# Attention layer followed by a mixture of routed and shared experts

A Trainium2 kernel in raw Bass, and a series of changes to it. Each change is traced through the code, then its result is given.

The kernel embeds tokens, applies multi-head attention, and then adds a top-4 routed mixture of experts and `SH` = 2 shared experts. The five engines run their own instruction streams, and semaphores written by hand order them around the eight banks of `ps`. A shared-expert chunk is `SH * FB` = 8 `up` matmuls into banks 0 to 3, 8 `gelu` activations from there into `act_t`, a `down` into bank 4 and a `mean` that empties bank 4. With 32 sequences and `CB` = 4 there are `NCH` = 8 chunks, counted by `f1_psum`, `f1_sb`, `f2_psum` and `shared_sb`. The routed tile loop gathers rows into `xg`, transposes them, and runs each tile through the expert weights copied to `w_t`, using banks 0 and 1 for the transposes, 2 and 3 for the up-projection and 4 and 5 for the down-projection.

## The inputs

The reference program's inputs, by name, type and shape:

~~~text
x: float32 [32, 125, 24]
L0_tok_W: float32 [128, 120]
L0_tok_b: float32 [128]
L0_tok_gamma: float32 [128]
L0_tok_beta: float32 [128]
L0_attn_Wq: float32 [128, 128]
L0_attn_bq: float32 [128]
L0_attn_Wk: float32 [128, 128]
L0_attn_bk: float32 [128]
L0_attn_Wv: float32 [128, 128]
L0_attn_bv: float32 [128]
L0_attn_Wo: float32 [128, 128]
L0_attn_bo: float32 [128]
L0_ffn_gate_w: float32 [16, 128]
L0_ffn_re_w1: float32 [16, 128, 512]
L0_ffn_re_b1: float32 [16, 512]
L0_ffn_re_w2: float32 [16, 512, 128]
L0_ffn_re_b2: float32 [16, 128]
L0_ffn_se_w1: float32 [2, 128, 512]
L0_ffn_se_b1: float32 [2, 512]
L0_ffn_se_w2: float32 [2, 512, 128]
L0_ffn_se_b2: float32 [2, 128]
~~~

## The kernel

This version passes the check below. Parts that the changes do not touch are left out, as marked.

~~~python
from contextlib import ExitStack
import concourse.bass as bass
from concourse import mybir
P = 128
F32 = mybir.dt.float32
ALU = mybir.AluOpType
ACT = mybir.ActivationFunctionType
AX = mybir.AxisListType
COLUMNS = [("tok_b", 1), ("tok_gamma", 1), ("tok_beta", 1), ("bk", 2), ("b1", 8), ("bv", 1)]
WIDE = [("wk", 256), ("wqv", 256), ("wo", 128), ("gate", 16), ("ident", 128), ("head_of", 16),
        ("before", 128), ("every", 128), ("before_e", 256), ("bq", 128), ("numbers", 136), ("item_no", 128),
        ("spare_no", 136), ("difference", 128)]
ROWS = [("bo", 128), ("ones", 128)]
def spans(groups):
    at, out = 0, {}
    for name, width in groups:
        out[name] = (at, at + width)
        at += width
    return out, at
def count(n, most):
    if isinstance(n, int):
        return None if n <= 0 else min(n, most)
    return n
def build(nc, xT, tok_w, columns, wide, rows, re_w1, re_w2, se_w1, se_w2, re_b2, se_b2, re_b1, out):
    D, B, T = xT.shape
    CTX = tok_w.shape[0] // D
    S = T - CTX + 1
    C = tok_w.shape[1]
    H, DH = 8, 16
    HP = 2 * DH
    G = H * HP // P
    E, _, F = re_w1.shape
    SH = se_w1.shape[0]
    EX = E + SH
    FB = F // P
    K = 4
    CB = 4
    NCH = B // CB
    QR = P // CB
    CW = CB * S
    N = B * S
    TS = P
    NT = (K * N + E * (TS - 1)) // TS
    WE = F + FB + FB * C
    U = 8
    PRE = 2
    MAGIC = 12582912.0
    BN_EPS = LN_EPS = 1e-5
    ATT_EPS = 1e-6
    col_at, col_n = spans(COLUMNS)
    wide_at, wide_n = spans(WIDE)
    row_at, row_n = spans(ROWS)
    with ExitStack() as ctx:
        def sb(name, shape):
            return ctx.enter_context(nc.sbuf_tensor(name, shape, F32))
        def sem(name):
            return ctx.enter_context(nc.semaphore(name))
        cols_sb = sb("cols_sb", [P, col_n])
        wide_sb = sb("wide_sb", [P, wide_n])
        rows_sb = sb("rows_sb", [1, row_n])
        tokw_sb = sb("tokw_sb", [CTX * D, C])
        w_all = sb("w_all", [P, E, WE])
        w1_sb = sb("w1_sb", [P, SH, F])
        w2_sb = sb("w2_sb", [P, SH, FB, C])
        xt_all = sb("xt_all", [P, B, S])
        store = sb("store", [P, B * C])
# ... lines 67 to 89 left out
        prob_t = w_flat[0:S, 16 * S:32 * S].rearrange("s (p h n t) -> s p h n t", p=2, h=2, n=4)
        hg_t = sb("hg_t", [P, 4, FB, TS])
        k_t = hg_t[:, :, :, :].rearrange("p n f t -> p (n f t)")[:, 0:4 * G * S].rearrange("p (n g s) -> p n g s", n=4, g=G)
        q_sb = sb("q_sb", [S, 2, H, DH])
# ... lines 94 to 106 left out
        BE = B * E
# ... lines 108 to 115 left out
        place = ctx.enter_context(nc.sbuf_tensor("place", [S, B, 8], mybir.dt.uint32))
# ... lines 117 to 123 left out
        comb_t = sb("comb_t", [P, 2, S])
        act_t = sb("act_t", [P, 2, FB, CW])
        total = sb("total", [S, E])
        tiles_of = sb("tiles_of", [S, E])
# ... lines 128 to 136 left out
        tile_u = ctx.enter_context(nc.sbuf_tensor("tile_u", [1, NT], mybir.dt.int32))
        item_of = sb("item_of", [P, NT])
        token_of = sb("token_of", [P, NT])
        item_u = ctx.enter_context(nc.sbuf_tensor("item_u", [P, NT], mybir.dt.uint32))
        token_u = ctx.enter_context(nc.sbuf_tensor("token_u", [P, NT], mybir.dt.uint32))
        b2_sb = h_flat[:, 0:CB * C].rearrange("p (n c) -> p n c", n=CB)
        row_sign = h_flat[0:S, 0:4 * TS].rearrange("s (n r) -> s n r", n=4)
        tile_hot = h_flat[0:S, 4 * TS:4 * TS + 4 * NT].rearrange("s (n t) -> s n t", n=4)
        xg = sb("xg", [P, U, C])
        xg_t = sb("xg_t", [P, 4, TS])
        yg = pad_v[:, 0:U * C].rearrange("p (n c) -> p n c", n=U)
        shared = x2_all
        back = w_flat[0:S, 0:8 * K * C].rearrange("s (n b k c) -> s n b k c", n=4, b=2, k=K)
        tokens = nc.dram_tensor("tokens", [N, C], F32, kind="Internal").ap()
        results = nc.dram_tensor("results", [1 + K * N + NT * TS, C], F32, kind="Internal").ap()
        ident = wide_sb[:, wide_at["ident"][0]:wide_at["ident"][1]]
        ident_s = ident[0:S, 0:S]
        wk = wide_sb[:, wide_at["wk"][0]:wide_at["wk"][1]].rearrange("p (g c) -> p g c", g=G)
        wqv = wide_sb[:, wide_at["wqv"][0]:wide_at["wqv"][1]]
# ... lines 156 to 168 left out
        def column(name, n=0):
            at = col_at[name][0] + n
            return cols_sb[:, at:at + 1]
        ps = ctx.enter_context(nc.psum_tensor("ps", [P, 8, 512], F32))
        M0, M1 = 6, 7
        LOW, HIGH = (0, 1, 2), (3,)
# ... lines 175 to 271 left out
        w_t_sb = sem("w_t_sb")
        xg_psum = sem("xg_psum")
        xg_sb = sem("xg_sb")
        up_psum = sem("up_psum")
        up_sb = sem("up_sb")
# ... lines 277 to 283 left out
        f1_psum = sem("f1_psum")
        f1_sb = sem("f1_sb")
        f2_psum = sem("f2_psum")
        shared_sb = sem("shared_sb")
        def after(eng, s, n, most=B, per=1):
            n = count(n, most)
            if n is not None:
                eng.wait_ge(s, n * per if per != 1 else n)
        def slots(eng, slot):
            lo = 4
            hi = B - 4
            for i in range(-4, lo):
                slot(i, i % 4)
            with eng.Fori(lo, hi - 3, 4) as i:
                for u in range(4):
                    slot(i + u, (lo + u) % 4)
            for i in range(hi, B + 1):
                slot(i, i % 4)
        def lives(b):
            return not isinstance(b, int) or 0 <= b < B
        def pairs(eng, step, lag, lo):
            for i in range(lo):
                step(i, i % 2)
            with eng.Fori(lo, B - 1, 2) as i:
                for u in range(2):
                    step(i + u, u)
            for i in range(B, B + lag):
                step(i, i % 2)
        def items(eng, step):
            for n in range(4):
                step(n, n)
            with eng.Fori(4, K * B - 4 - 19, 20) as n:
                for u in range(20):
                    step(n + u, u % 4)
            for n in range(K * B - 4, K * B):
                step(n, n % 4)
        def slots_of_tiles(eng, slot):
            lo = U
            hi = lo + (NT - 2 - lo) // U * U
            for i in range(-2, lo):
                slot(i, i % U)
            with eng.Fori(lo, hi - (U - 1), U) as i:
                for u in range(U):
                    slot(i + u, u)
            for i in range(hi, NT):
                slot(i, i % U)
        def rounds(t, r, first):
            return 16 * (t // U + first) if isinstance(t, int) else t * (16 // U) + (16 * first - 16 // U * r)
        def has(t):
            return not isinstance(t, int) or 0 <= t < NT
        block = ctx.enter_context(nc.Block())
        @block.sync
        def _(sp):
# ... lines 337 to 344 left out
            for e in range(0, E, 4):
                sp.dma_start(w_all[:, e:e + 4, 0:F], re_w1[e:e + 4].rearrange("e h f -> h e f")).then_inc(w_in, 16)
                for c in range(FB):
                    sp.dma_start(w_all[:, e:e + 4, F + FB + c * C:F + FB + (c + 1) * C],
                                 re_w2[e:e + 4, c * P:(c + 1) * P].rearrange("e p h -> p e h")).then_inc(w_in, 16)
            sp.dma_start(w_all[:, :, F:F + FB], re_b1).then_inc(w_in, 16)
            sp.dma_start(w1_sb[:, :, :], se_w1.rearrange("e h f -> h e f")).then_inc(w_in, 16)
            sp.dma_start(w2_sb[:, :, :, :].rearrange("p e c h -> p (e c) h"),
# ... lines 353 to 365 left out
            def fetch(m, r):
                after(sp, routed_added, 2 * m - 6)
                sp.dma_start(back[:, r, :, :, :], items_y[:, bass.ds(2 * m, 2), :, :]).then_inc(back_in[r], 16)
# ... lines 369 to 378 left out
        W_ALL = 16 * (E // 4 * (1 + FB) + 3)
        @block.gpsimd
        def _(pool):
# ... lines 382 to 384 left out
            nc.gpsimd.memset(v_pad[:, :, :, DH:DH + 1], 1.0).then_inc(pads_zero, 1)
            nc.gpsimd.memset(comb[:, :, :], 1.0 / SH).then_inc(pads_zero, 1)
            nc.gpsimd.memset(comb_b[:, :, :, :], 0.0).then_inc(pads_zero, 1)
            pool.wait_ge(bo_sb, 2)
            def residual(b, p):
                if lives(b):
                    pool.wait_ge(x_ln, b + 1)
                    nc.gpsimd.tensor_tensor(y_all[:, b, :], y_all[:, b, :], bo_all[:, :], ALU.add)\
                      .then_inc(bias_added, 1)
                if lives(b - 5):
                    pool.wait_ge(h2_sb, b - 4)
                    nc.gpsimd.tensor_copy(y_all[:, b - 5, :], h2[:, 1 - p, :]).then_inc(h2_kept, 1)
# ... lines 397 to 412 left out
            def load(t):
                if t >= U:
                    pool.wait_ge(xg_psum, t - U + 1)
                pool.indirect_dma_start(xg[:, t % U, :], None, tokens,
                                        bass.IndirectOffsetOnAxis(ap=token_u[:, t:t + 1], axis=0))\
                    .then_inc(xg_in[t % U], 16)
            def save(t):
                pool.wait_ge(yg_sb, t + 1)
                pool.indirect_dma_start(results, bass.IndirectOffsetOnAxis(ap=item_u[:, t:t + 1], axis=0),
                                        yg[:, t % U, :], None).then_inc(yg_out[t % U], 16)
# ... lines 423 to 428 left out
            nc.gpsimd.memset(b2_sb[:, :, :], 0.0).then_inc(b2_zero, 1)
        @block.tensor
        def _(pe):
            pe.wait_ge(tokw_in, 32)
            windows = frames.rearrange("p (b t) -> p b t", b=B)
            def tok_chunk(c, p):
                after(pe, tok_sb, c - 1, NCH)
                nc.tensor.matmul(ps[:, p, 0:CW], tokw_sb[:, :], windows[:, c * CB:(c + 1) * CB, 0:S],
                                 start=True, stop=True).then_inc(tok_psum, 1)
            for c in range(NCH):
# ... lines 439 to 442 left out
            for c in range(NCH):
                pe.wait_ge(yt_sb, c + 1)
                after(pe, y_sb, c - 1)
                for s in range(CB):
                    mm = nc.tensor.transpose(ps[0:S, 2 + c % 2, s * C:(s + 1) * C],
                                             yt[:, c % 2, s * S:(s + 1) * S], ident)
                mm.then_inc(y_psum, 1)
            nc.tensor.matmul(ps[0:1, M1, 0:C], column("bv"), wo, start=True, stop=False)
            nc.tensor.matmul(ps[0:1, M1, 0:C], ones[0:1, 0:1], bo, start=False, stop=True).then_inc(bo_psum, 1)
            pe.wait_ge(bo_sb, 1)
            nc.tensor.matmul(ps[0:S, M1, 0:C], ones, bo_v[:, :], start=True, stop=True).then_inc(bo_psum, 1)
            pe.wait_ge(bo_sb, 2)
            def slot(i, r):
                steady = not isinstance(i, int)
                def m0_free(x, k, q, o):
                    for s, n, per in ((x_t_sb, x, 1), (k_sb, k, G), (q_t_sb, q, 1), (o_t_sb, o, 1)):
                        if n is not None:
                            after(pe, s, n, per=per)
                def m1_free(qv, ks, o, pr):
                    for s, n, per in ((qv_sb, qv, 2), (ks_read, ks, 1), (o_sb, o, 1), (h2_sb, pr, 1)):
                        if n is not None:
                            after(pe, s, n, per=per)
                def scores(half):
# ... lines 466 to 471 left out
                    for j in (2 * half, 2 * half + 1):
                        for g in range(G):
                            rows_j = slice(HP * j, HP * j + HP)
                            mm = nc.tensor.matmul(ps[0:S, j, g * S:(g + 1) * S], q_t[rows_j, (r + 1) % 2, g, :],
                                                  k_t[rows_j, (r + 1) % 4, g, :], start=True, stop=True)
                    mm.then_inc(s_psum, 1)
                def turn_prob(half):
                    b = i
                    if not lives(b):
                        return
                    pe.wait_ge(s_exp, 2 * b + half + 1)
                    after(pe, o_low, b)
                    after(pe, o_high, b)
                    for n in range(4):
                        mm = nc.tensor.transpose(ps[0:S, 4 + half, n * S:(n + 1) * S],
                                                 prob[:, r % 2, half, n, :], ident_s)
                    mm.then_inc(p_t_psum, 1)
                def outputs(g):
                    b = i
                    if not lives(b):
                        return
                    pe.wait_ge(p_t_sb, 2 * b + 2)
                    probs = prob_t[:, r % 2, :, :, :].rearrange("s h (j g) t -> s g (h j) t", g=G)
                    mm = nc.tensor.matmul(ps[:, 4 + g, 0:4 * S],
                                          v_pad[:, r, 4 * g:4 * g + 4, :].rearrange("s h d -> s (h d)"),
                                          probs[:, g, :, :], start=True, stop=True)
                    if g == G - 1:
                        mm.then_inc(pv_psum, 1)
                scores(0)
                if lives(i + 2):
                    b = i + 2
                    after(pe, k_sb, b + 1, per=G)
                    m1_free(*((None, None, None, b - 3) if steady else (b, b, b - 3, b - 3)))
                    nc.tensor.matmul(ps[0:S, M1, 0:2 * C], xlnt[:, r % 2, :], wqv,
                                     start=True, stop=True).then_inc(qv_psum, 1)
                    for g in range(G):
                        mm = nc.tensor.matmul(ps[0:S, M1, 2 * C:2 * C + H], k_t[:, (r + 2) % 4, g, :],
                                              head_of[:, g, :], start=(g == 0), stop=(g == G - 1))
                    mm.then_inc(ks_psum, 1)
                turn_prob(0)
                if lives(i + 3):
                    b = i + 3
                    pe.wait_ge(x_ln, b + 1)
                    m0_free(*((None, None, None, b - 4) if steady else (b, b, b - 1, b - 4)))
                    nc.tensor.transpose(ps[:, M0, 0:S], xln[:, (r + 3) % 2, :], ident_s).then_inc(x_t_psum, 1)
                scores(1)
                turn_prob(1)
                if lives(i - 1):
# ... lines 520 to 523 left out
                    for g in range(G):
                        mm = nc.tensor.transpose(ps[0:S, M1, g * P:(g + 1) * P], o_pad[:, (r + 3) % 2, g, :], ident)
                    mm.then_inc(o_psum, 1)
                if lives(i + 3):
# ... lines 528 to 530 left out
                    for g in range(G):
                        mm = nc.tensor.matmul(ps[:, M0, g * S:(g + 1) * S], wk[:, g, :], xlnt[:, (r + 3) % 2, :],
                                              start=True, stop=True)
                    mm.then_inc(k_psum, 1)
                outputs(0)
                if lives(i + 2):
# ... lines 537 to 539 left out
                    for g in range(G):
                        mm = nc.tensor.transpose(ps[:, M0, g * S:(g + 1) * S],
                                                 qpad[:, r % 2, g * 4:(g + 1) * 4, :].rearrange("s h d -> s (h d)"),
                                                 ident_s)
                    mm.then_inc(q_t_psum, 1)
                if lives(i - 1):
                    b = i - 1
                    pe.wait_ge(o_sb, b + 1)
                    m0_free(*((None, None, None, None) if steady else (b + 5, b + 5, b + 3, b)))
                    nc.tensor.transpose(ps[:, M0, G * S:(G + 1) * S],
                                        onorm[:, (r + 3) % 2, :, :].rearrange("s h d -> s (h d)"),
                                        ident_s).then_inc(o_t_psum, 1)
                outputs(1)
                if lives(i - 1):
                    b = i - 1
                    pe.wait_ge(o_t_sb, b + 1)
                    m1_free(*((None, None, None, None) if steady else (b + 4, b + 4, b + 1, b)))
                    nc.tensor.matmul(ps[0:S, M1, 0:C], o_t[:, (r + 3) % 2, :], wo,
                                     start=True, stop=True).then_inc(pr_psum, 1)
            slots(pe, slot)
            def up(c, e, fb):
                after(pe, f1_sb, c * (SH * FB) + (e * FB + fb - FB + 1), 10 ** 6)
                nc.tensor.matmul(ps[:, fb, 0:CW], w1_sb[:, e, fb * P:(fb + 1) * P],
                                 xt_all[:, bass.ts(c, CB), :], start=True, stop=True).then_inc(f1_psum, 1)
            def down(c, of):
                for s in of:
                    for e in range(SH):
                        if s == 0:
                            if e == 0:
                                after(pe, shared_sb, c, 10 ** 6)
                            pe.wait_ge(f1_sb, c * (SH * FB) + (e + 1) * FB)
                        for fb in range(FB):
                            mm = nc.tensor.matmul(ps[0:S, 4, s * C:(s + 1) * C], act_t[:, e, fb, s * S:(s + 1) * S],
                                                  w2_sb[:, e, fb, :], start=(e == 0 and fb == 0),
                                                  stop=(e == SH - 1 and fb == FB - 1))
                if of[-1] == CB - 1:
                    mm.then_inc(f2_psum, 1)
            def chunk(c, between=None):
                for e in range(SH):
                    for fb in range(FB):
                        up(c, e, fb)
                if between is not None:
                    between()
                down(c, range(CB))
            for c in range(NCH + 1):
                if c < NCH:
# ... lines 586 to 588 left out
                    for s in range(CB):
                        mm = nc.tensor.transpose(ps[:, 6 + c % 2, s * S:(s + 1) * S], x2_all[:, c * CB + s, :],
                                                 ident_s)
                    mm.then_inc(x2t_psum, 1)
                if c > 0:
                    pe.wait_ge(x2t_sb, c)
                    after(pe, lg_sb, c - 2)
                    for s in range(CB):
                        mm = nc.tensor.matmul(ps[0:S, 5 - c % 2, s * E:(s + 1) * E], xt_all[:, (c - 1) * CB + s, :],
                                              gate_w, start=True, stop=True)
                    mm.then_inc(lg_psum, 1)
                    if c == 1:
                        pe.wait_ge(w_in, W_ALL)
                    up(0, (c - 1) // FB, (c - 1) % FB)
            pe.wait_ge(lg_sb, NCH)
            def ranks():
                pe.wait_ge(chosen_ok, NCH)
                flat = chosen[:, :, :].rearrange("s b e -> s (b e)")
                nc.tensor.matmul(ps[0:S, 7, 0:B * E], every, flat, start=True, stop=True).then_inc(ranks_psum, 1)
                nc.tensor.matmul(ps[0:S, 6, 0:B * E], before, flat, start=True, stop=True).then_inc(ranks_psum, 1)
            down(0, range(0, 2))
            ranks()
            down(0, range(2, CB))
            def item_step(n, p):
                pe.wait_ge(sign_sb, n + 1)
                pe.wait_ge(hot_sb, n + 1)
                start = isinstance(n, int) and n == 0
                stop = isinstance(n, int) and n == K * B - 1
                nc.tensor.matmul(ps[:, 5, 0:NT], row_sign[:, p, :], tile_hot[:, p, :],
                                 start=start, stop=stop).then_inc(items_psum, 1)
            items(pe, item_step)
            pe.wait_ge(sums_sb, 1)
            nc.tensor.matmul(ps[:, 7, 0:NT], difference, item_of[:, :], start=True, stop=True).then_inc(found_psum, 1)
            chunk(1)
            def slot(i, r):
                if has(i + 2):
                    t, q = i + 2, (r + 2) % U
                    pe.wait_ge(xg_in[q], rounds(t, q, 1))
                    after(pe, xg_sb, t - 1, NT)
                    nc.tensor.transpose(ps[:, q % 2, 0:TS], xg[:, q, :], ident).then_inc(xg_psum, 1)
                if has(i + 1):
                    t, q = i + 1, (r + 1) % U
                    pe.wait_ge(xg_sb, t + 1)
                    pe.wait_ge(w_t_sb, t + 1)
                    after(pe, up_sb, (t - 1), NT)
                    for fb in range(FB):
                        mm = nc.tensor.matmul(ps[:, 2 + q % 2, fb * TS:(fb + 1) * TS], w_t[:, q % 4, fb * P:(fb + 1) * P],
                                              xg_t[:, q % 4, :], start=True, stop=True)
                    mm.then_inc(up_psum, 1)
                if has(i):
                    pe.wait_ge(up_sb, i + 1)
                    after(pe, yg_sb, i - 1, NT)
                    for fb in range(FB):
                        at = F + FB + fb * C
                        mm = nc.tensor.matmul(ps[:, 4 + r % 2, 0:C], hg_t[:, r % 4, fb, :], w_t[:, r % 4, at:at + C],
                                              start=(fb == 0), stop=(fb == FB - 1))
                    mm.then_inc(down_psum, 1)
            slots_of_tiles(pe, slot)
            pe.wait_ge(yg_sb, NT)
            def turn_weights(m):
                pe.wait_ge(cb_sb, m + 1)
                after(pe, cbt_sb, m, 10 ** 6)
                for p in range(2):
                    mm = nc.tensor.transpose(ps[:, 5, p * S:(p + 1) * S],
                                             comb_b[:, p, :, :].rearrange("s b e -> s (b e)"), ident_s)
                mm.then_inc(cbt_psum, 1)
            def biases(m):
                pe.wait_ge(cbt_sb, m + 1)
                pe.wait_ge(b2_in, 16 * 2 * CB)
                after(pe, b2_added, 2 * m, 10 ** 6)
                for p in range(2):
                    nc.tensor.matmul(ps[0:S, 6 + p, 0:CB * C], comb_t[:, p, :],
                                     b2_sb[:, :, :].rearrange("p n c -> p (n c)"),
                                     start=True, stop=True).then_inc(b2_psum, 1)
            def last_chunk(m):
                turn_weights(m)
                chunk(m + PRE, lambda: biases(m))
            last_chunk(0)
            with pe.Fori(1, NCH // 2) as m:
                last_chunk(m)
            for c in range(PRE + NCH // 2, NCH):
                chunk(c)
        @block.scalar
        def _(act):
            act.dma_start(tokw_sb[:, :], tok_w).then_inc(tokw_in, 16)
            act.dma_start(cols_sb[:, :], columns).then_inc(tokw_in, 16)
            act.wait_ge(tokw_in, 32)
            nc.scalar.activation(bn_t[:, 0:1], column("tok_b"), ACT.Relu).then_inc(relu_ready, 1)
            for c in range(NCH):
                act.wait_ge(tok_psum, c + 1)
                nc.scalar.activation(hid_t[:, c * CB:(c + 1) * CB, :].rearrange("p b s -> p (b s)"),
                                     ps[:, c % 2, 0:CW], ACT.Relu, bias=column("tok_b")).then_inc(tok_sb, 1)
            act.wait_ge(bn_var, 1)
            nc.scalar.activation(bn_t[:, 1:2], bn_t[:, 0:1], ACT.Sqrt).then_inc(bn_std, 1)
            act.wait_ge(bn_step, 5)
            for c in range(NCH + 1):
# ... lines 685 to 699 left out
            def slot(i, r):
                def exp(half):
                    b = i + 1
                    if lives(b):
                        act.wait_ge(s_sub, 2 * b + half + 1)
                        x = prob[:, (r + 1) % 2, half, :, :]
                        nc.scalar.activation(x, x, ACT.Exp).then_inc(s_exp, 1)
                def keep_prob_t(half):
                    b = i
                    if lives(b):
                        act.wait_ge(p_t_psum, 2 * b + half + 1)
                        after(act, pv_psum, b - 1)
                        nc.scalar.copy(prob_t[:, r % 2, half, :, :].rearrange("s n t -> s (n t)"),
                                       ps[0:S, 4 + half, 0:4 * S]).then_inc(p_t_sb, 1)
                keep_prob_t(0)
                if lives(i + 3):
                    b = i + 3
                    act.wait_ge(x_t_psum, b + 1)
                    after(act, qv_psum, b - 1)
                    nc.scalar.copy(xlnt[:, (r + 3) % 2, :], ps[:, M0, 0:S]).then_inc(x_t_sb, 1)
                exp(0)
                keep_prob_t(1)
                if lives(i + 3):
                    b = i + 3
                    act.wait_ge(k_psum, b + 1)
                    after(act, s_psum, 2 * b - 6, 2 * B)
                    for g in range(G):
                        nc.scalar.activation(k_t[:, (r + 3) % 4, g, :], ps[:, M0, g * S:(g + 1) * S], ACT.Relu,
                                             bias=column("bk", g)).then_inc(k_sb, 1)
                if lives(i + 2):
                    b = i + 2
                    act.wait_ge(q_t_psum, b + 1)
                    after(act, o_t_psum, b - 2)
                    after(act, s_psum, 2 * b - 2, 2 * B)
                    nc.scalar.copy(q_t[:, r % 2, :, :].rearrange("p g s -> p (g s)"),
                                   ps[:, M0, 0:G * S]).then_inc(q_t_sb, 1)
                if lives(i - 1):
                    b = i - 1
                    act.wait_ge(o_t_psum, b + 1)
                    after(act, pr_psum, b - 1)
                    nc.scalar.copy(o_t[:, (r + 3) % 2, :], ps[:, M0, G * S:(G + 1) * S]).then_inc(o_t_sb, 1)
                exp(1)
                if lives(i):
                    b = i
                    act.wait_ge(pv_psum, b + 1)
                    after(act, o_psum, b - 1)
                    for j in LOW:
                        rows_j = slice(HP * j, HP * j + HP)
                        cp = nc.scalar.copy(o_pad[rows_j, r % 2, :, :], ps[rows_j, 4:6, j * S:(j + 1) * S])
                    cp.then_inc(o_low, 1)
            slots(act, slot)
            def gelu(c, e, fb):
                act.wait_ge(f1_psum, c * (SH * FB) + (e * FB + fb + 1))
                nc.scalar.activation(act_t[:, e, fb, :], ps[:, fb, 0:CW], ACT.Gelu,
                                     bias=column("b1", e * FB + fb)).then_inc(f1_sb, 1)
            act.wait_ge(var2, 1)
            nc.scalar.activation(std2[:, :], rstd2[:, :], ACT.Sqrt).then_inc(std2_ok, 1)
            act.wait_ge(shift_ok, 1)
            for c in range(NCH + 2):
                if c < NCH:
                    for b in range(c * CB + 2, (c + 1) * CB):
                        nc.scalar.activation(x2_all[:, b, :], y_all[:, b, :], ACT.Identity, scale=rstd2[:, b:b + 1],
                                             bias=shift2[:, b:b + 1]).then_inc(x2_act, 1)
                if 0 < c < NCH + 1:
                    act.wait_ge(x2t_psum, c)
                    nc.scalar.copy(xt_all[:, (c - 1) * CB:c * CB, :].rearrange("p b s -> p (b s)"),
                                   ps[:, 7 - c % 2, 0:CW]).then_inc(x2t_sb, 1)
                if c > 1:
                    gelu(0, (c - 2) // FB, (c - 2) % FB)
            act.wait_ge(g_diff, NCH)
            nc.scalar.activation(left[:, :, :], left[:, :, :], ACT.Exp).then_inc(g_exp, 1)
            nc.scalar.activation(gate_v[:, :, :], gate_v[:, :, :], ACT.Exp).then_inc(g_exp, 1)
            def exp_picked():
                act.wait_ge(g_diff, NCH + 1)
                nc.scalar.activation(gate_v[:, :, :], gate_v[:, :, :], ACT.Exp).then_inc(g_exp, 1)
            def mean(c):
                act.wait_ge(f2_psum, c + 1)
                nc.scalar.activation(shared[:, bass.ts(c, CB), :].rearrange("s b c -> s (b c)"),
                                     ps[0:S, 4, 0:CB * C], ACT.Copy, scale=1.0 / SH).then_inc(shared_sb, 1)
            def chunk(c):
                after(act, f2_psum, c, 10 ** 6)
                for e in range(SH):
                    for fb in range(FB):
                        gelu(c, e, fb)
                mean(c)
            act.wait_ge(tokens_out, 16 * NCH)
            exp_picked()
            mean(0)
            def item_step(n, p):
                act.wait_ge(rows_ok, 1)
                after(act, items_psum, n - 3, K * B)
                nc.scalar.activation(row_sign[:, p, :], numbers[0:S, 0:TS], ACT.Sign,
                                     bias=row_bias[:, bass.ds(n, 1)]).then_inc(sign_sb, 1)
            items(act, item_step)
            chunk(1)
            def slot(i, r):
                if has(i + 1):
                    t, q = i + 1, (r + 1) % U
                    act.wait_ge(up_psum, t + 1)
                    after(act, down_psum, t - 3, NT)
                    for fb in range(FB):
                        g = nc.scalar.activation(hg_t[:, q % 4, fb, :], ps[:, 2 + q % 2, fb * TS:(fb + 1) * TS], ACT.Gelu,
                                                 bias=w_t[:, q % 4, F + fb:F + fb + 1])
                    g.then_inc(up_sb, 1)
            slots_of_tiles(act, slot)
            def last_chunk(m):
                act.wait_ge(cbt_psum, m + 1)
                after(act, b2_psum, 2 * m, 10 ** 6)
                nc.scalar.copy(comb_t[:, :, :].rearrange("p n s -> p (n s)"), ps[:, 5, 0:2 * S]).then_inc(cbt_sb, 1)
                chunk(m + PRE)
            last_chunk(0)
            with act.Fori(1, NCH // 2) as m:
                last_chunk(m)
            for c in range(PRE + NCH // 2, NCH):
                chunk(c)
        @block.vector
        def _(dve):
            v = nc.vector
            dve.wait_ge(tokw_in, 32)
            for c in range(NCH):
                dve.wait_ge(tok_sb, c + 1)
                v.bn_stats(bn_st[:, c, :], hid_t[:, c * CB:(c + 1) * CB, :].rearrange("p b s -> p (b s)"))\
                 .then_inc(tok_stats, 1)
            dve.wait_ge(tok_stats, NCH)
            v.bn_aggr(bn_mv[:, :], bn_st[:, :, :]).then_inc(bn_step, 1)
            dve.wait_ge(bn_step, 1)
            dve.wait_ge(relu_ready, 1)
            v.tensor_scalar(bn_t[:, 0:1], bn_mv[:, 1:2], BN_EPS, None, ALU.add).then_inc(bn_var, 1)
            dve.wait_ge(bn_std, 1)
# ... lines 829 to 835 left out
            v.tensor_scalar(bn_t[:, 3:4], bn_t[:, 3:4], -1.0, None, ALU.mult).then_inc(bn_step, 1)
            def join_stats(mean, var, done, ready):
                v.tensor_tensor(mean[:, :], st_all[:, :, 1], st_all[:, :, 4], ALU.add).then_inc(ln_step, 1)
                v.tensor_tensor(half_gap[:, :], st_all[:, :, 1], st_all[:, :, 4], ALU.subtract).then_inc(ln_step, 1)
                dve.wait_ge(ln_step, done + 2)
                v.tensor_scalar(mean[:, :], mean[:, :], 0.5, None, ALU.mult).then_inc(ln_step, 1)
                v.scalar_tensor_tensor(half_gap[:, :], half_gap[:, :], 0.25 * C, half_gap[:, :],
                                       ALU.mult, ALU.mult).then_inc(ln_step, 1)
# ... lines 844 to 861 left out
                def row_max(half):
                    scores = ps[0:S, 2 * half:2 * half + 2, 0:G * S].rearrange("s j (g t) -> s j g t", g=G)
                    return scores, smax[:, (r + 1) % 2, half, :].rearrange("s (j g) -> s j g", g=G)
                def find_max(half):
                    if scored:
                        dve.wait_ge(s_psum, 2 * (i + 1) + half + 1)
                        scores, top4 = row_max(half)
                        v.tensor_reduce(top4, scores, AX.X, ALU.max).then_inc(s_max, 1)
                def below_max(half):
                    if scored:
                        scores, top4 = row_max(half)
                        dve.wait_ge(s_max, 2 * (i + 1) + half + 1)
                        after(dve, p_t_psum, 2 * (i + 1) - 3 + half, 2 * B)
                        v.tensor_tensor(x[:, half, :, :, :], scores,
                                        top4.unsqueeze(3).broadcast_to([S, 2, G, S]), ALU.subtract).then_inc(s_sub, 1)
# ... lines 877 to 942 left out
            def then(ins):
                steps[0] += 1
                ins.then_inc(gstep, 1)
                dve.wait_ge(gstep, steps[0])
            def sequences(c):
                return slice(c * CB, (c + 1) * CB)
# ... lines 949 to 952 left out
                def normalise(of):
                    for b in of:
                        v.tensor_scalar(x2_all[:, b, :], y_all[:, b, :], mean2[:, b:b + 1], rstd2[:, b:b + 1],
                                        ALU.subtract, ALU.mult).then_inc(x2_sb, 1)
# ... lines 957 to 1012 left out
            then(v.tensor_tensor(total[:, 1:E], upto[:, 1:E, B - 1], upto[:, 0:E - 1, B - 1], ALU.subtract))
            then(v.tensor_scalar(tiles_of[:, :], total[:, :], 1.0 / TS, (TS - 1) / (2.0 * TS), ALU.mult, ALU.add))
            then(v.tensor_scalar(tiles_of[:, :], tiles_of[:, :], MAGIC, None, ALU.add))
            then(v.tensor_scalar(tiles_of[:, :], tiles_of[:, :], MAGIC, None, ALU.subtract))
# ... lines 1017 to 1019 left out
            then(v.tensor_tensor(tile_end[:, :], tile_at[:, :], tiles_of[:, :], ALU.add))
            then(v.tensor_scalar(slot_at[:, :], tile_at[:, :], float(TS), None, ALU.mult))
            then(v.tensor_tensor(slot_at[:, 1:E], slot_at[:, 1:E], upto[:, 0:E - 1, B - 1], ALU.subtract))
            then(v.tensor_tensor(upto[:, :, :], upto[:, :, :], rank_in, ALU.add))
            then(v.tensor_tensor(upto[:, :, :], upto[:, :, :],
                                 slot_at[:, :].unsqueeze(2).broadcast_to([S, E, B]), ALU.add))
            for k in range(K):
                then(v.tensor_tensor(hit[:, :, :], pick[:, k, :, :], upto[:, :, :].rearrange("s e b -> s b e"),
                                     ALU.mult))
                then(v.tensor_reduce(slot_f[:, k, :], hit[:, :, :], AX.X, ALU.add))
            then(v.tensor_scalar(slot_tile[:, :, :], slot_f[:, :, :], 1.0 / TS, -(TS - 1) / (2.0 * TS),
                                 ALU.mult, ALU.add))
            then(v.tensor_scalar(slot_tile[:, :, :], slot_tile[:, :, :], MAGIC, None, ALU.add))
            then(v.tensor_scalar(slot_tile[:, :, :], slot_tile[:, :, :], MAGIC, None, ALU.subtract))
            then(v.scalar_tensor_tensor(slot_row[:, :, :], slot_tile[:, :, :], float(TS), slot_f[:, :, :],
                                        ALU.mult, ALU.subtract))
            v.tensor_scalar(slot_row[:, :, :], slot_row[:, :, :], 0.5, None, ALU.add).then_inc(rows_ok, 1)
# ... lines 1037 to 1042 left out
            def item_step(n, p):
                after(dve, items_psum, n - 3, K * B)
                v.tensor_scalar(tile_hot[:, p, :], numbers[0:S, 0:NT], tile_at_n[:, bass.ds(n, 1)],
                                item_no[:, bass.ds(n, 1)], ALU.is_equal, ALU.mult).then_inc(hot_sb, 1)
# ... lines 1047 to 1056 left out
            v.tensor_copy(token_u[:, :], token_of[:, :]).then_inc(items_ok, 1)
            v.tensor_copy(item_u[:, :], item_of[:, :]).then_inc(items_ok, 1)
            ended = h_flat[0:1, 0:NT * (E - 1)].rearrange("o (t e) -> o t e", t=NT)
            then(v.tensor_tensor(ended, tile_end[0:1, 0:E - 1].unsqueeze(1).broadcast_to([1, NT, E - 1]),
                                 numbers[0:1, 0:NT].unsqueeze(2).broadcast_to([1, NT, E - 1]), ALU.is_le))
            then(v.tensor_reduce(tile_e[:, :], ended, AX.X, ALU.add))
            v.tensor_copy(tile_u[:, :], tile_e[:, :]).then_inc(tiles_ok, 1)
            dve.wait_ge(tiles_ok, 1)
            dve.wait_ge(comb_ok, K - 1)
            dve.wait_ge(gates_ok, 1)
            def slot(i, r):
                if has(i + 2):
                    t, q = i + 2, (r + 2) % U
                    e = dve.value_load(tile_u[0:1, bass.ds(t, 1)], min_val=0, max_val=E - 1)
                    after(dve, down_psum, t - 3, NT)
                    v.tensor_copy(w_t[:, q % 4, :], w_all[:, e, :]).then_inc(w_t_sb, 1)
                    dve.wait_ge(xg_psum, t + 1)
                    after(dve, up_psum, t - 3, NT)
                    v.tensor_copy(xg_t[:, q % 4, :], ps[:, q % 2, 0:TS]).then_inc(xg_sb, 1)
                if has(i):
                    dve.wait_ge(down_psum, i + 1)
                    if not (isinstance(i, int) and i < U):
                        dve.wait_ge(yg_out[r], rounds(i, r, 0))
                    v.tensor_copy(yg[:, r, :], ps[:, 4 + r % 2, 0:C]).then_inc(yg_sb, 1)
            slots_of_tiles(dve, slot)
            def combine(b, r, half):
                for k in range(K):
                    ins = v.scalar_tensor_tensor(y_all[:, b, :], back[:, r, half, k, :], gate_v[:, k, bass.ds(b, 1)],
                                                 y_all[:, b, :], ALU.mult, ALU.add)
                    if k < K - 1:
                        ins.then_inc(part, 1)
                        dve.wait_ge(part, b * (K - 1) + (k + 1))
                    else:
                        ins.then_inc(routed_added, 1)
            def turn_in(m):
                after(dve, cbt_psum, m, 10 ** 6)
                for p in range(2):
                    cp = v.tensor_copy(comb_b[:, p, :, 0:EX], comb[:, bass.ds(8 * m + CB * p, CB), :])
                cp.then_inc(cb_sb, 1)
# ... lines 1096 to 1118 left out
def kernel(**inputs):
# ... lines 1120 to 1124 left out
    H, DH = 8, 16
    C = a["L0_tok_W"].shape[0]
    E, _, F = a["L0_ffn_re_w1"].shape
    B, T, D = a["x"].shape
    f32 = np.float32
    def padded_heads(w):
        o = np.zeros(w.shape[:-1] + (H, 2 * DH), f32)
        o[..., :DH] = w.reshape(w.shape[:-1] + (H, DH))
        return o.reshape(w.shape[:-1] + (2 * H * DH,))
    S, K = T - a["L0_tok_W"].shape[1] // D + 1, 4
    NT = (K * B * S + E * (P - 1)) // P
# ... lines 1136 to 1163 left out
    args = [nc.dram_tensor(k, v.shape, mb.dt.from_np(v.dtype), kind="ExternalInput").ap() for k, v in arrays.items()]
    args.append(nc.dram_tensor("y", (B, S, C), mb.dt.float32, kind="ExternalOutput").ap())
# ... lines 1166 to 1168 left out
~~~

## The check

Each version is built for the chip and then run in the instruction-level simulator with its race detector on. The run must end, and the outputs must be finite and agree with the reference within bounds. A version can fail by a data race (a PSUM bank conflict among them), a semaphore race, a deadlock, NaN or inf, wrong values, a read of memory that it has not written, or a refusal by the build. The simulator fills memory that was never written with NaN and refuses most reads of bytes that still belong to an earlier tile.

## Change 1, to the kernel above

~~~diff
--- before.py
+++ after.py
@@ -43,7 +43,7 @@
     NT = (K * N + E * (TS - 1)) // TS
     WE = F + FB + FB * C
     U = 8
-    PRE = 2
+    PRE = 3
     MAGIC = 12582912.0
     BN_EPS = LN_EPS = 1e-5
     ATT_EPS = 1e-6
@@ -609,6 +609,8 @@
             down(0, range(0, 2))
             ranks()
             down(0, range(2, CB))
+            for n in range(SH * FB):
+                up(1, n // FB, n % FB)
             def item_step(n, p):
                 pe.wait_ge(sign_sb, n + 1)
                 pe.wait_ge(hot_sb, n + 1)
@@ -619,7 +621,9 @@
             items(pe, item_step)
             pe.wait_ge(sums_sb, 1)
             nc.tensor.matmul(ps[:, 7, 0:NT], difference, item_of[:, :], start=True, stop=True).then_inc(found_psum, 1)
-            chunk(1)
+            down(1, range(CB))
+            for n in range(SH * FB):
+                up(2, n // FB, n % FB)
             def slot(i, r):
                 if has(i + 2):
                     t, q = i + 2, (r + 2) % U
@@ -663,6 +667,7 @@
             def last_chunk(m):
                 turn_weights(m)
                 chunk(m + PRE, lambda: biases(m))
+            down(PRE - 1, range(CB))
             last_chunk(0)
             with pe.Fori(1, NCH // 2) as m:
                 last_chunk(m)
@@ -776,22 +781,26 @@
                 act.wait_ge(f2_psum, c + 1)
                 nc.scalar.activation(shared[:, bass.ts(c, CB), :].rearrange("s b c -> s (b c)"),
                                      ps[0:S, 4, 0:CB * C], ACT.Copy, scale=1.0 / SH).then_inc(shared_sb, 1)
-            def chunk(c):
+            def gelus(c):
                 after(act, f2_psum, c, 10 ** 6)
                 for e in range(SH):
                     for fb in range(FB):
                         gelu(c, e, fb)
+            def chunk(c):
+                gelus(c)
                 mean(c)
             act.wait_ge(tokens_out, 16 * NCH)
             exp_picked()
             mean(0)
+            gelus(1)
             def item_step(n, p):
                 act.wait_ge(rows_ok, 1)
                 after(act, items_psum, n - 3, K * B)
                 nc.scalar.activation(row_sign[:, p, :], numbers[0:S, 0:TS], ACT.Sign,
                                      bias=row_bias[:, bass.ds(n, 1)]).then_inc(sign_sb, 1)
             items(act, item_step)
-            chunk(1)
+            mean(1)
+            gelus(2)
             def slot(i, r):
                 if has(i + 1):
                     t, q = i + 1, (r + 1) % U
@@ -807,6 +816,7 @@
                 after(act, b2_psum, 2 * m, 10 ** 6)
                 nc.scalar.copy(comb_t[:, :, :].rearrange("p n s -> p (n s)"), ps[:, 5, 0:2 * S]).then_inc(cbt_sb, 1)
                 chunk(m + PRE)
+            mean(PRE - 1)
             last_chunk(0)
             with act.Fori(1, NCH // 2) as m:
                 last_chunk(m)
~~~

The change raises `PRE` to 3, issues the `up` and `gelu` work of chunk 1 before the item steps and of chunk 2 before the tile loop, and runs chunk 2's `down` and `mean` after that loop. Two things are to be checked: whether `gelus(2)` has read `ps` banks 0 to 3 before tile matmuls overwrite them, and whether `act_t` keeps chunk 2 until `down(PRE - 1)`.

A chunk's 8 `up` matmuls go over banks 0 to 3 twice. The last one ahead of the tile loop is `up(2, 1, 3)`, and its `after(pe, f1_sb, ...)` asks for 16 + 4 + 3 - 3 = 20. That covers ScalarE through `gelu(2, 0, 3)`. The second pass of reads, `gelu(2, 1, 0)` to `gelu(2, 1, 3)`, makes counts 21 to 24, and `down(PRE - 1, range(CB))`, which waits for 24, stands behind the loop.

TensorE's next matmul is tile 0's transpose into `ps[:, q % 2, 0:TS]`, bank 0. It waits for `xg_in[0]` to reach 16, a gather's count, and `after(pe, xg_sb, t - 1, NT)` emits nothing for -1. `gelu(2, 1, 0)` reads bank 0 on `f1_psum` >= 21, which `up(2, 1, 0)` supplies. Nothing puts the read before the overwrite, and both use the same quadrants.

`act_t` itself keeps chunk 2: the tile activations write `hg_t`, and chunk 3's gelus wait for `f2_psum` >= 3, which `down(PRE - 1, range(CB))` supplies. The race is on bank 0.

Verdict: it fails with a data race.

Result: the version failed with a data race.

~~~text
PsumBankConflict: PSUM bank conflict (core 0): Activation READ(ps) and the earlier PE WRITE(ps) both use PSUM bank 0, partitions 0-31, and nothing orders them: the earlier instruction is PE instruction #1287 and engine Activation is only synchronized with PE instructions through #1283. Two engines may not access one 2048-byte PSUM bank within the same 32-partition quadrant at the same time, reads included and whether or not their bytes overlap (here partitions 0-127 on PE and 0-127 on Activation): the bank is one single-ported RAM per partition and the hardware does not arbitrate. On trn2 the NEFF runs to completion and NRT reports TRAINIUM_NC_ERROR_TYPE_PSUM_COLLISION (NRT_EXEC_COMPLETED_WITH_ERR, code 1004), a colliding read can return corrupted data and a colliding Activation or DVE write is mostly dropped; measured for every pairing of a PE write, an Activation read or write and a DVE read or write in one block, clean across quadrants and across banks. Order the two with a semaphore wait, or put them on different banks. (neuron-cc's scheduler fences such pairs, in a pass concourse does not run; Tile serializes the accesses to each PSUM bank.)
[cut]
~~~

## Change 2, to the kernel above

~~~diff
--- before.py
+++ after.py
@@ -43,7 +43,7 @@
     NT = (K * N + E * (TS - 1)) // TS
     WE = F + FB + FB * C
     U = 8
-    PRE = 2
+    PRE = 3
     MAGIC = 12582912.0
     BN_EPS = LN_EPS = 1e-5
     ATT_EPS = 1e-6
@@ -609,6 +609,8 @@
             down(0, range(0, 2))
             ranks()
             down(0, range(2, CB))
+            for n in range(SH * FB):
+                up(1, n // FB, n % FB)
             def item_step(n, p):
                 pe.wait_ge(sign_sb, n + 1)
                 pe.wait_ge(hot_sb, n + 1)
@@ -619,13 +621,15 @@
             items(pe, item_step)
             pe.wait_ge(sums_sb, 1)
             nc.tensor.matmul(ps[:, 7, 0:NT], difference, item_of[:, :], start=True, stop=True).then_inc(found_psum, 1)
-            chunk(1)
+            down(1, range(CB))
+            for n in range(SH * FB):
+                up(2, n // FB, n % FB)
             def slot(i, r):
                 if has(i + 2):
                     t, q = i + 2, (r + 2) % U
                     pe.wait_ge(xg_in[q], rounds(t, q, 1))
                     after(pe, xg_sb, t - 1, NT)
-                    nc.tensor.transpose(ps[:, q % 2, 0:TS], xg[:, q, :], ident).then_inc(xg_psum, 1)
+                    nc.tensor.transpose(ps[:, 6 + q % 2, 0:TS], xg[:, q, :], ident).then_inc(xg_psum, 1)
                 if has(i + 1):
                     t, q = i + 1, (r + 1) % U
                     pe.wait_ge(xg_sb, t + 1)
@@ -776,15 +780,18 @@
                 act.wait_ge(f2_psum, c + 1)
                 nc.scalar.activation(shared[:, bass.ts(c, CB), :].rearrange("s b c -> s (b c)"),
                                      ps[0:S, 4, 0:CB * C], ACT.Copy, scale=1.0 / SH).then_inc(shared_sb, 1)
-            def chunk(c):
+            def gelus(c):
                 after(act, f2_psum, c, 10 ** 6)
                 for e in range(SH):
                     for fb in range(FB):
                         gelu(c, e, fb)
+            def chunk(c):
+                gelus(c)
                 mean(c)
             act.wait_ge(tokens_out, 16 * NCH)
             exp_picked()
             mean(0)
+            gelus(1)
             def item_step(n, p):
                 act.wait_ge(rows_ok, 1)
                 after(act, items_psum, n - 3, K * B)
~~~

The change sets `PRE` to 3, issues TensorE's `up` calls for chunks 1 and 2 early, adds `gelus(1)` before the item steps, and sends the `xg` transposes to `ps` banks 6 and 7. Two things are to be checked: whether VectorE's copy into `xg_t` reads the bank the transpose wrote, and whether ScalarE's `gelu` and `mean` calls match TensorE's `up` and `down` calls chunk by chunk.

The transpose now writes `ps[:, 6 + q % 2, 0:TS]`, while VectorE's line is still `v.tensor_copy(xg_t[:, q % 4, :], ps[:, q % 2, 0:TS])`. The copy takes banks 0 and 1, which hold `up(2, ...)` products, so tiles would get wrong data. That fault lies in the tile loop; `down(1, range(CB))` stands ahead of the loop on TensorE.

On ScalarE, `gelus(1)` before the item steps raises `f1_sb` from 8 to 16. After the items, `chunk(1)` is still there and calls `gelus(1)` again. Its waits, `f2_psum` >= 1 and `f1_psum` >= 9, were met long before, so after the last `Sign` it rewrites `act_t[:, 0, 0, :]`, from a bank 0 that `up(1, 1, 0)` has since overwritten.

TensorE's last item matmul waits for `sign_sb` 128, which orders it after the `Sign` only. `down(1, range(CB))` then waits for `f1_sb` 12 and 16, both met by the first pass, and reads `act_t[:, 0, 0, :]`. Nothing orders this read against the second write. Chunk 2, moreover, has `up` calls with no `gelu` or `down`, a fault met only later.

Verdict: it fails with a data race.

Result: the version failed with a data race.

~~~text
RaceCondition: Single-core race (core 0)
READ(act_t) without proper synchronization with prior op WRITE(act_t) which is Activation instruction #589, but this READ is only synchronized with Activation instructions through #588.
Prior Instruction I-4066 : ACT Activation wait:S[f1_psum]>=9 out=[dt.float32@act_t_set:[[3872, 128], [1, 484]]] in=[dt.float32@ps_set:[[4096, 128], [1, 484]], dt.float32@cols_sb_set+5:[[14, 128], [1, 1]], 1, 0] func=ActivationFunctionType.Gelu  update:S[f1_sb]++1
Current Instruction I-2616 :  PE Matmult wait:S[f1_sb]>=12 out=[dt.float32@ps_set+2048:[[4096, 121], [1, 128]]] in=[dt.float32@w2_sb_set:[[1024, 128], [1, 128]], dt.float32@act_t_set:[[3872, 128], [1, 121]]] start_tensor_calc=True stop_tensor_calc=False tile_size=(128, 128) tile_position=(0, 0) 
~~~

## Change 3, to the kernel above

~~~diff
--- before.py
+++ after.py
@@ -43,7 +43,7 @@
     NT = (K * N + E * (TS - 1)) // TS
     WE = F + FB + FB * C
     U = 8
-    PRE = 2
+    PRE = 3
     MAGIC = 12582912.0
     BN_EPS = LN_EPS = 1e-5
     ATT_EPS = 1e-6
@@ -609,6 +609,8 @@
             down(0, range(0, 2))
             ranks()
             down(0, range(2, CB))
+            for n in range(SH * FB):
+                up(1, n // FB, n % FB)
             def item_step(n, p):
                 pe.wait_ge(sign_sb, n + 1)
                 pe.wait_ge(hot_sb, n + 1)
@@ -619,17 +621,21 @@
             items(pe, item_step)
             pe.wait_ge(sums_sb, 1)
             nc.tensor.matmul(ps[:, 7, 0:NT], difference, item_of[:, :], start=True, stop=True).then_inc(found_psum, 1)
-            chunk(1)
+            down(1, range(CB))
+            for n in range(SH * FB):
+                up(2, n // FB, n % FB)
             def slot(i, r):
                 if has(i + 2):
                     t, q = i + 2, (r + 2) % U
                     pe.wait_ge(xg_in[q], rounds(t, q, 1))
                     after(pe, xg_sb, t - 1, NT)
-                    nc.tensor.transpose(ps[:, q % 2, 0:TS], xg[:, q, :], ident).then_inc(xg_psum, 1)
+                    nc.tensor.transpose(ps[:, 6 + q % 2, 0:TS], xg[:, q, :], ident).then_inc(xg_psum, 1)
                 if has(i + 1):
                     t, q = i + 1, (r + 1) % U
                     pe.wait_ge(xg_sb, t + 1)
                     pe.wait_ge(w_t_sb, t + 1)
+                    if isinstance(t, int) and t == 0:
+                        pe.wait_ge(f1_sb, PRE * SH * FB)
                     after(pe, up_sb, (t - 1), NT)
                     for fb in range(FB):
                         mm = nc.tensor.matmul(ps[:, 2 + q % 2, fb * TS:(fb + 1) * TS], w_t[:, q % 4, fb * P:(fb + 1) * P],
@@ -663,6 +669,7 @@
             def last_chunk(m):
                 turn_weights(m)
                 chunk(m + PRE, lambda: biases(m))
+            down(PRE - 1, range(CB))
             last_chunk(0)
             with pe.Fori(1, NCH // 2) as m:
                 last_chunk(m)
@@ -776,22 +783,26 @@
                 act.wait_ge(f2_psum, c + 1)
                 nc.scalar.activation(shared[:, bass.ts(c, CB), :].rearrange("s b c -> s (b c)"),
                                      ps[0:S, 4, 0:CB * C], ACT.Copy, scale=1.0 / SH).then_inc(shared_sb, 1)
-            def chunk(c):
+            def gelus(c):
                 after(act, f2_psum, c, 10 ** 6)
                 for e in range(SH):
                     for fb in range(FB):
                         gelu(c, e, fb)
+            def chunk(c):
+                gelus(c)
                 mean(c)
             act.wait_ge(tokens_out, 16 * NCH)
             exp_picked()
             mean(0)
+            gelus(1)
             def item_step(n, p):
                 act.wait_ge(rows_ok, 1)
                 after(act, items_psum, n - 3, K * B)
                 nc.scalar.activation(row_sign[:, p, :], numbers[0:S, 0:TS], ACT.Sign,
                                      bias=row_bias[:, bass.ds(n, 1)]).then_inc(sign_sb, 1)
             items(act, item_step)
-            chunk(1)
+            mean(1)
+            gelus(2)
             def slot(i, r):
                 if has(i + 1):
                     t, q = i + 1, (r + 1) % U
@@ -807,6 +818,7 @@
                 after(act, b2_psum, 2 * m, 10 ** 6)
                 nc.scalar.copy(comb_t[:, :, :].rearrange("p n s -> p (n s)"), ps[:, 5, 0:2 * S]).then_inc(cbt_sb, 1)
                 chunk(m + PRE)
+            mean(PRE - 1)
             last_chunk(0)
             with act.Fori(1, NCH // 2) as m:
                 last_chunk(m)
@@ -1072,7 +1084,7 @@
                     v.tensor_copy(w_t[:, q % 4, :], w_all[:, e, :]).then_inc(w_t_sb, 1)
                     dve.wait_ge(xg_psum, t + 1)
                     after(dve, up_psum, t - 3, NT)
-                    v.tensor_copy(xg_t[:, q % 4, :], ps[:, q % 2, 0:TS]).then_inc(xg_sb, 1)
+                    v.tensor_copy(xg_t[:, q % 4, :], ps[:, 6 + q % 2, 0:TS]).then_inc(xg_sb, 1)
                 if has(i):
                     dve.wait_ge(down_psum, i + 1)
                     if not (isinstance(i, int) and i < U):
~~~

The change starts chunks 1 and 2 of the shared experts earlier, finishes chunk 2 after the tile loop, moves the `xg` transposes to `ps` banks 6 and 7, and adds an `f1_sb` wait at tile 0. Two things are to be checked: whether every tile write to `ps` follows the last read of its bank's earlier contents, and whether `act_t` holds chunk 2 intact until `down(PRE - 1)`.

`gelus(2)` reads banks 0 to 3, and the wait ahead of tile 0's up-projection asks for 3 * 2 * 4 = 24, every gelu of chunks 0 to 2. Tile 1's write to bank 3 is behind it. The eight `up(2, ...)` and `down(1, range(CB))` precede that wait, so ScalarE can reach 24. From tile 2, `up_sb` >= t - 1 covers the bank's previous reader. In banks 6 and 7, `xg_sb` >= t - 1 covers VectorE's copy, which reads `ps[:, 6 + q % 2, 0:TS]`; tiles 0 and 1 wait for gathers whose offsets are `token_u`, which VectorE writes in the routing arithmetic after it has used the `ranks` and `difference` products in those banks. Bank 4 waits for `up_sb` >= 1, queued on ScalarE behind `mean(1)`, bank 5 is ordered as before the change, and the Trainium skill's PSUM page calls both engines' queues strict FIFO.

Tile activations write `hg_t`. The next `act_t` writes, `gelus(3)`, wait for `f2_psum` >= 3, and `down(PRE - 1, range(CB))` posts the third, after its own `f1_sb` waits of 20 and 24. `mean(PRE - 1)` pairs with it, and chunks 3 to 6 and 7 follow in the same order on both engines.

Verdict: it passes the check.

Result: the version passed the check.
